# A change to a kernel

A Trainium2 kernel in Tile. Each change is traced through the code before it is run; then its result is given, and at the end why.

## The reference

~~~python
import numpy as np
import jax
import jax.numpy as jnp
def _softmax(x, axis=-1):
    return jax.nn.softmax(x, axis=axis)
def _gelu(x):
    return jax.nn.gelu(x, approximate=True)
def _silu(x):
    return jax.nn.silu(x)
def _sigmoid(x):
    return jax.nn.sigmoid(x)
def _layernorm(x, axis=-1, eps=1e-05):
    m = jnp.mean(x, axis=axis, keepdims=True)
    v = jnp.var(x, axis=axis, keepdims=True)
    return (x - m) / jnp.sqrt(v + eps)
def _scatter_add(tgt, idx, src, axis=0):
    return tgt.at[idx].add(src)
def _segment_sum(src, seg, n):
    return jax.ops.segment_sum(src, seg, n)
kernel_name = 'mk_cond_resid_d2_seqx_r4_6b83bc'
def setup_inputs(seed: int=0):
    np.random.seed(seed)
    _w = jnp.asarray
    def _rec_inputs():
        import jax
        import jax.numpy as jnp
        _rk = jax.random.key(seed)
        x = -0.000125 + 0.9999 * jax.random.normal(jax.random.fold_in(_rk, 1), (16, 256, 256), jnp.float32)
        _lenS = 256 - jax.random.randint(jax.random.fold_in(_rk, 7), (16,), 0, max(1, 256 // 4) + 1, jnp.int32)
        _lenS2 = 256 - jax.random.randint(jax.random.fold_in(_rk, 8), (16,), 0, max(1, 256 // 4) + 1, jnp.int32)
        cond_8 = jax.random.uniform(jax.random.fold_in(_rk, 11), (16, 8), jnp.float32, 0.0, 0.983423)
        return (x, cond_8)
    x, cond_8 = _rec_inputs()
    def _L0_cond_setup():
        import jax, jax.numpy as jnp
        import numpy as np
        B, S, D = (16, 512, 256)
        E, H = (8, 512)
        key = jax.random.key(seed)
        ks = jax.random.split(key, 8)
        scale = 0.02
        x = jax.random.normal(ks[0], (B, S, D), dtype=jnp.float32)
        opcode_onehot = jax.random.uniform(ks[1], (B, E), dtype=jnp.float32)
        W_up = jax.random.normal(ks[2], (E, H, D), dtype=jnp.float32) * scale
        b_up = jnp.zeros((E, H), dtype=jnp.float32)
        W_gate = jax.random.normal(ks[3], (E, H, D), dtype=jnp.float32) * scale
        b_gate = jnp.zeros((E, H), dtype=jnp.float32)
        W_down = jax.random.normal(ks[4], (E, D, H), dtype=jnp.float32) * scale
        b_down = jnp.zeros((E, D), dtype=jnp.float32)
        return {'x': x, 'opcode_onehot': opcode_onehot, 'W_up': W_up, 'b_up': b_up, 'W_gate': W_gate, 'b_gate': b_gate, 'W_down': W_down, 'b_down': b_down}
    _L0_cond_all = _L0_cond_setup()
    _L0_cond_in = {k: v for k, v in _L0_cond_all.items() if k in ('W_up', 'b_up', 'W_gate', 'b_gate', 'W_down', 'b_down')}
    del _L0_cond_all
    def _L1_cond_setup():
        import jax, jax.numpy as jnp
        import numpy as np
        TOP_K = 2
        NUM_MOE_LAYERS = 12
        def _gemma_mlp(x, gate_w, up_w, down_w):
            g = jnp.einsum('bsh,hi->bsi', x, gate_w)
            u = jnp.einsum('bsh,hi->bsi', x, up_w)
            return jnp.einsum('bsi,ih->bsh', jax.nn.gelu(g, approximate=True) * u, down_w)
        key = jax.random.key(seed)
        ks = jax.random.split(key, 8)
        B, S, H, I, E = (32, 64, 256, 1024, 8)
        std = 0.02
        return {'x': jax.random.normal(ks[0], (B, S, H), jnp.float32), 'router_logits': jax.random.normal(ks[1], (B, E), jnp.float32), 'skill_gate': jax.random.normal(ks[2], (E, H, I), jnp.float32) * std, 'skill_up': jax.random.normal(ks[3], (E, H, I), jnp.float32) * std, 'skill_down': jax.random.normal(ks[4], (E, I, H), jnp.float32) * std, 'shared_gate': jax.random.normal(ks[5], (H, I), jnp.float32) * std, 'shared_up': jax.random.normal(ks[6], (H, I), jnp.float32) * std, 'shared_down': jax.random.normal(ks[7], (I, H), jnp.float32) * std}
    _L1_cond_all = _L1_cond_setup()
    _L1_cond_in = {k: v for k, v in _L1_cond_all.items() if k in ('skill_gate', 'skill_up', 'skill_down', 'shared_gate', 'shared_up', 'shared_down')}
    del _L1_cond_all
    return {'x': x, 'cond_8': cond_8, 'L0_cond_W_up': _L0_cond_in['W_up'], 'L0_cond_b_up': _L0_cond_in['b_up'], 'L0_cond_W_gate': _L0_cond_in['W_gate'], 'L0_cond_b_gate': _L0_cond_in['b_gate'], 'L0_cond_W_down': _L0_cond_in['W_down'], 'L0_cond_b_down': _L0_cond_in['b_down'], 'L1_cond_skill_gate': _L1_cond_in['skill_gate'], 'L1_cond_skill_up': _L1_cond_in['skill_up'], 'L1_cond_skill_down': _L1_cond_in['skill_down'], 'L1_cond_shared_gate': _L1_cond_in['shared_gate'], 'L1_cond_shared_up': _L1_cond_in['shared_up'], 'L1_cond_shared_down': _L1_cond_in['shared_down']}
def reference(x, cond_8, L0_cond_W_up, L0_cond_b_up, L0_cond_W_gate, L0_cond_b_gate, L0_cond_W_down, L0_cond_b_down, L1_cond_skill_gate, L1_cond_skill_up, L1_cond_skill_down, L1_cond_shared_gate, L1_cond_shared_up, L1_cond_shared_down):
    import jax
    import jax.numpy as jnp
    def _L0_cond_ref(x, opcode_onehot, W_up, b_up, W_gate, b_gate, W_down, b_down):
        import jax, jax.numpy as jnp
        import numpy as np
        B, S, D = (16, 512, 256)
        E, H = (8, 512)
        expert = jnp.argmax(opcode_onehot, axis=-1)
        wu, bu = (W_up[expert], b_up[expert])
        wg, bg = (W_gate[expert], b_gate[expert])
        wd, bd = (W_down[expert], b_down[expert])
        up = jnp.einsum('bsd,bhd->bsh', x, wu) + bu[:, None, :]
        gate = jnp.einsum('bsd,bhd->bsh', x, wg) + bg[:, None, :]
        hidden = jax.nn.silu(up) * gate
        out = jnp.einsum('bsh,bdh->bsd', hidden, wd) + bd[:, None, :]
        return out
    def _L1_cond_ref(x, router_logits, skill_gate, skill_up, skill_down, shared_gate, shared_up, shared_down):
        import jax, jax.numpy as jnp
        import numpy as np
        TOP_K = 2
        NUM_MOE_LAYERS = 12
        def _gemma_mlp(x, gate_w, up_w, down_w):
            g = jnp.einsum('bsh,hi->bsi', x, gate_w)
            u = jnp.einsum('bsh,hi->bsi', x, up_w)
            return jnp.einsum('bsi,ih->bsh', jax.nn.gelu(g, approximate=True) * u, down_w)
        B = x.shape[0]
        E = skill_gate.shape[0]
        rw = jax.nn.softmax(router_logits.astype(jnp.float32), axis=-1)
        w, sel = jax.lax.top_k(rw, TOP_K)
        w = w / w.sum(axis=-1, keepdims=True)
        w = w.astype(x.dtype)
        scale = 1.0 / NUM_MOE_LAYERS
        w = scale * w + (1.0 - scale) * jax.lax.stop_gradient(w)
        dense_w = jnp.zeros((B, E), x.dtype).at[jnp.arange(B)[:, None], sel].add(w)
        def step(acc, params):
            g, u, d, we = params
            return (acc + we[:, None, None] * _gemma_mlp(x, g, u, d), None)
        out, _ = jax.lax.scan(step, jnp.zeros_like(x), (skill_gate, skill_up, skill_down, dense_w.T))
        out = out + _gemma_mlp(x, shared_gate, shared_up, shared_down)
        return out
    x = x + _L0_cond_ref(x, cond_8, L0_cond_W_up, L0_cond_b_up, L0_cond_W_gate, L0_cond_b_gate, L0_cond_W_down, L0_cond_b_down)
    x = x + _L1_cond_ref(x, cond_8, L1_cond_skill_gate, L1_cond_skill_up, L1_cond_skill_down, L1_cond_shared_gate, L1_cond_shared_up, L1_cond_shared_down)
    return x
_drawn_inputs = setup_inputs
def setup_inputs(seed=0):
    import zlib
    import numpy as np
    out = dict(_drawn_inputs(seed))
    spreads = {'L0_cond_b_up': (0.0, 0.8), 'L0_cond_b_gate': (0.0, 0.8), 'L0_cond_b_down': (0.0, 0.1)}
    factors = {}
    for name, (base, spread) in spreads.items():
        noise = np.random.default_rng([zlib.crc32(name.encode()), seed]).standard_normal(out[name].shape)
        drawn = base * np.exp(spread * noise) if base else spread * noise
        out[name] = jnp.asarray(drawn.astype(out[name].dtype))
    for name, factor in factors.items():
        out[name] = (out[name] * factor).astype(out[name].dtype)
    return out
~~~

## The kernel

This version passes the check below.

~~~python
from contextlib import ExitStack
from functools import partial
import concourse.bass as bass
import concourse.tile as tile
from concourse import mybir
from concourse._compat import with_exitstack
F32 = mybir.dt.float32
I32 = mybir.dt.int32
AF = mybir.ActivationFunctionType
ALU = mybir.AluOpType
AX = mybir.AxisListType
FLT_MAX = 3.4028234663852886e38
B, S, D, E = 16, 256, 256, 8
H0, H1 = 512, 1024
P = 128
KD = D // P
KPS = (H0 // P // 2, H1 // P // 2)
NPR = B // 2
NA = 2 * B
NP1 = (B - 1 - E + 1) // 2
NP2 = (NA - E) // 2
NS1, NS2 = B - 1 - 2 * NP1, NA - 2 * NP2
NF = 5
NB = 3
N2 = 2 * S
QW = 2 * 4 * P
QB = QW + 4
SCALE = 1.0 / 12
SPINS = 5
STEPS = (
    ("X", "A11", "B11"),
    ("Y", "A12", "B21"),
    ("X", "S2", "T2"),
    ("Q", "S1", "nT1"),
    ("X", "nS3", "nT3"),
    ("Y", "A22", "nT4"),
    ("Q", "nS4", "B22"),
)
OPENS = (True, True, False, True, False, True, False)
A_AT = {"A11": 0, "A12": 1, "A21": 2, "A22": 3}
S_AT = {"S1": 0, "S2": 1, "nS3": 2, "nS4": 3}
C11, C21, C12, C22 = range(4)
B_AT = {"B11": 0, "B21": 1, "T2": 2, "B22": 3, "nT1": 4, "nT3": 5, "nT4": 6}
UP, SINGLE_UP = 2, 8
@with_exitstack
def kernel_body(
    ctx: ExitStack,
    tc: tile.TileContext,
    x: bass.AP,
    cond: bass.AP,
    wq0: bass.AP,
    wd0: bass.AP,
    wq1: bass.AP,
    wd1: bass.AP,
    out: bass.AP,
):
    nc = tc.nc
    SP, POOL = mybir.EngineType.SP, mybir.EngineType.Pool
    ENGINES = [SP, POOL, *(getattr(mybir.EngineType, e) for e in ("PE", "DVE", "Activation"))]
    ctx.enter_context(tc.manual_schedule())
    const = ctx.enter_context(tc.tile_pool(name="const", bufs=1))
    dram = ctx.enter_context(tc.tile_pool(name="dram", bufs=1, space=bass.MemoryType.DRAM))
    ps = ctx.enter_context(tc.tile_pool(name="ps", bufs=1, space=bass.MemoryType.PSUM))
    x1d = dram.tile([B, P, KD, S], F32, name="x1d")
    RINGS = {
        "q": (6, QB), "s": (5, QB), "d": (2, 4 * KPS[1] * P), "ds": (2, 4 * KPS[1] * P),
        "c": (2, 8 * S), "bt": (7, 7 * S), "xt": (2, 7 * S), "xs": (2, KD * S), "cp": (6, N2),
        "as": (0, N2), "dz": (5, S), "ys": (3, 4 * S), "z": (1, 4 * S), "bq": (6, 4),
    }
    BANKS = {"X": 2, "Y": 2, "Q": 2, "A": 1, "B": 1}
    rings = {
        tag: [const.tile([P, width], F32, name=f"{tag}{i}") for i in range(n)]
        for tag, (n, width) in RINGS.items()
    }
    rings |= {
        tag: [ps.tile([P, N2], F32, name=f"{tag}{i}") for i in range(n)] for tag, n in BANKS.items()
    }
    turns = {tag: list(range(len(ring))) for tag, ring in rings.items()}
    spare = const.tile([P, 4 * KPS[1] * P], F32, name="spare")
    for i, (tag, at) in enumerate((("xs", 2), ("xs", 3), ("as", 0), ("as", 1))):
        rings[tag].insert(at, spare[:, i * N2 : (i + 1) * N2])
        turns[tag].append(at)
    rings["d"].append(spare)
    HELD = ("s", "d", "bt", "ys", "cp", "dz")
    turns |= {("later", tag): [] for tag in HELD}
    def take(tag, *shape, of=None):
        i = turns[tag].pop(0)
        if tag not in HELD:
            turns[tag].append(i)
        else:
            assert (tag, of) not in turns
            turns[tag, of] = i
        t = rings[tag][i]
        n = 1
        for d in shape:
            n *= d
        t = t[:, :n]
        if len(shape) == 1:
            return t
        names = "abcd"[: len(shape)]
        return t.rearrange(
            f"p ({' '.join(names)}) -> p {' '.join(names)}", **dict(zip(names, shape))
        )
    def when_free(tag, f):
        if turns[tag] and not turns["later", tag]:
            f()
        else:
            turns["later", tag].append(f)
    def give(tag, of):
        turns[tag].append(turns.pop((tag, of)))
        if turns["later", tag]:
            turns["later", tag].pop(0)()
    def bank(tag):
        return take(tag, N2)
    lg0 = const.tile([1, 1, E], F32, name="lg0")
    nc.sync.dma_start(lg0.rearrange("p b e -> p (b e)"), cond[:, :E])
    lg = const.tile([P, B, E], F32, name="lg")
    first_x = take("xs", KD, S)
    nc.sync.dma_start(first_x, x[0])
    nc.sync.dma_start(lg.rearrange("p b e -> p (b e)"), cond.partition_broadcast(P))
    idle = take("cp", N2, of="idle")
    nc.vector.memset(idle, 1.0)
    spin = bank("Y")
    for _ in range(SPINS):
        nc.tensor.matmul(spin, lhsT=idle[:, :P], rhs=idle, start=True, stop=True)
    give("cp", "idle")
    em8 = const.tile([P, E], F32, name="em8")
    for e in range(E):
        nc.vector.memset(em8[:, e : e + 1], float(e - E))
    em8b = em8.unsqueeze(1).to_broadcast([P, B, E])
    num = const.tile([P, NA], F32, name="num")
    for i in range(NA):
        nc.gpsimd.memset(num[:, i : i + 1], float(i))
    def over_experts(t):
        return t.unsqueeze(2).to_broadcast([P, B, E])
    ats = const.tile([P, NA], F32, name="ats")
    made = {}
    steps = [[]]
    class Recorder:
        def __getattr__(self, name):
            return lambda *args: steps[-1].append(partial(getattr(nc.vector, name), *args))
        @staticmethod
        def step():
            steps.append([])
    def step(v):
        if v is not nc.vector:
            v.step()
    def as_index(v, dst, src, shift, most):
        v.tensor_scalar(dst, src, float(shift), float(most), ALU.add, ALU.min)
    def first_largest(v, t, k, at):
        n, b = t.shape[0], t.shape[1]
        m = const.tile([n, b], F32, name=f"m_{k}")
        v.tensor_reduce(m, t, AX.X, ALU.max)
        cand = const.tile([n, b, E], F32, name=f"cand_{k}")
        v.tensor_tensor(cand, t, m.unsqueeze(2).to_broadcast([n, b, E]), ALU.is_equal)
        v.tensor_tensor(
            cand, cand, em8[:n].unsqueeze(1).to_broadcast([n, b, E]), ALU.mult
        )
        v.tensor_reduce(at, cand, AX.X, ALU.min)
        return m
    sq = [take(tag, KD, 2, S, of="sq") for tag in ("z", "ys")]
    def square(i, n):
        return sq[i].rearrange("p c t s -> p (c t s)")[:, : n * n].rearrange("p (i j) -> p i j", i=n)
    def order_of_work(v, n, at, layer):
        tt, red = v.tensor_tensor, v.tensor_reduce
        a, b = square(0, n), square(1, n)
        numn = num[:, :n]
        def rows(t):
            return t.unsqueeze(2).to_broadcast([P, n, n])
        def cols(t):
            return t.unsqueeze(1).to_broadcast([P, n, n])
        def small(name, dt=F32):
            return const.tile([P, n], dt, name=f"{name}_{layer}")
        count, rank, odd, key, pos = map(small, ("count", "rank", "odd", "key", "pos"))
        ri = small("ri", I32)
        tt(b, rows(numn), cols(numn), ALU.is_gt)
        step(v)
        tt(a, rows(at), cols(at), ALU.is_equal)
        step(v)
        red(count, a, AX.X, ALU.add)
        step(v)
        tt(a, a, b, ALU.mult)
        step(v)
        red(rank, a, AX.X, ALU.add)
        step(v)
        v.tensor_copy(ri, rank)
        v.tensor_single_scalar(ri, ri, 1, ALU.bitwise_and)
        v.tensor_copy(odd, ri)
        tt(count, count, rank, ALU.subtract)
        tt(count, count, odd, ALU.add)
        v.tensor_scalar(count, count, 1.0, 4096.0, ALU.is_equal, ALU.mult)
        v.scalar_tensor_tensor(key, at, float(n), numn, ALU.mult, ALU.add)
        tt(key, key, count, ALU.add)
        tt(a, rows(key), cols(key), ALU.is_gt)
        step(v)
        red(pos, a, AX.X, ALU.add)
        step(v)
        tt(a, rows(numn), cols(pos), ALU.is_equal)
        step(v)
        def sorted_(dst, x):
            tt(b, a, x, ALU.mult)
            step(v)
            red(dst, b, AX.X, ALU.add)
            step(v)
        t = small("t")
        sorted_(t, cols(at))
        as_index(v, exs[layer], t, E, E - 1)
        made[layer, "e"] = len(steps)
        i = num[:, :B].unsqueeze(1).unsqueeze(1).to_broadcast([P, n, n // B, B])
        a4, b4 = (q.rearrange("p s (k b) -> p s k b", b=B) for q in (a, b))
        tt(b4, a4, i, ALU.mult)
        step(v)
        red(t, b, AX.X, ALU.add)
        step(v)
        as_index(v, bs[layer], t, 0, B - 1)
        made[layer, "b"] = len(steps)
        red(more, count, AX.X, ALU.add)
        step(v)
        v.tensor_scalar(more, more, -1.0 / (2 * 4096), E / 2, ALU.mult, ALU.add)
        v.tensor_scalar(more_i[layer], more, 0.0, float(MOST[layer]), ALU.max, ALU.min)
        if layer:
            sorted_(wsort, cols(wts.rearrange("p k b -> p (k b)")))
            v.tensor_scalar(nwsort, wsort, -1.0, None, ALU.mult)
    exs = [const.tile([P, n], I32, name=f"exs_{i}") for i, n in enumerate((B, NA))]
    bs = [const.tile([P, n], I32, name=f"bs_{i}") for i, n in enumerate((B, NA))]
    wsort = const.tile([P, NA], F32, name="wsort")
    nwsort = const.tile([P, NA], F32, name="nwsort")
    wts = const.tile([P, 2, B], F32, name="wts")
    more = const.tile([P, 1], F32, name="more")
    MOST = ((NS1 - 1) // 2, NS2 // 2)
    more_i = [const.tile([P, 1], I32, name=f"more_{i}") for i in range(2)]
    at1, at2 = ats[:, :B], ats[:, B:]
    def choices(v):
        tt, red = v.tensor_tensor, v.tensor_reduce
        hot = [const.tile([P, B, E], F32, name=f"hot_{k}") for k in range(2)]
        tt(hot[0], em8b, over_experts(at1), ALU.is_equal)
        step(v)
        lg2 = const.tile([P, B, E], F32, name="lg2")
        v.tensor_scalar(lg2, hot[0], -2.0, 1.0, ALU.mult, ALU.add)
        step(v)
        v.scalar_tensor_tensor(lg2, lg2, FLT_MAX, lg, ALU.mult, ALU.min)
        step(v)
        first_largest(v, lg2, 2, at2)
        step(v)
        tt(hot[1], em8b, over_experts(at2), ALU.is_equal)
        step(v)
        v.tensor_scalar(ats, ats, float(-E), -1.0, ALU.max, ALU.min)
        tot = const.tile([P, B], F32, name="tot")
        red(tot, rw, AX.X, ALU.add)
        step(v)
        v.reciprocal(tot, tot)
        tt(rw, rw, over_experts(tot), ALU.mult)
        step(v)
        for k in range(2):
            tt(hot[k], rw, hot[k], ALU.mult)
            step(v)
            red(wts[:, k, :], hot[k], AX.X, ALU.add)
            step(v)
        den = const.tile([P, B], F32, name="den")
        tt(den, wts[:, 0, :], wts[:, 1, :], ALU.add)
        v.reciprocal(den, den)
        step(v)
        wsc = const.tile([P, 2, B], F32, name="wsc")
        for k in range(2):
            tt(wts[:, k, :], wts[:, k, :], den, ALU.mult)
        v.tensor_scalar(wsc, wts, SCALE, None, ALU.mult)
        v.scalar_tensor_tensor(wts, wts, 1.0 - SCALE, wsc, ALU.mult, ALU.add)
        step(v)
        order_of_work(v, NA, ats, 1)
    at0 = const.tile([1, 1], F32, name="at0")
    idx0 = const.tile([1, 1], I32, name="idx0")
    first_largest(nc.vector, lg0, 0, at0)
    as_index(nc.vector, idx0, at0, E, E - 1)
    def held(t, i, most, engine=SP):
        return nc.values_load(
            t[0:1, i : i + 1],
            engines=[engine],
            min_val=0,
            max_val=most,
            skip_runtime_bounds_check_because="held between 0 and the largest index when it is made",
        )
    class Unit:
        def __init__(self, n, layer, at, batches_at=None):
            self.n, self.layer, self.at, self.batches_at = n, layer, at, batches_at
            self.kp = KPS[layer]
            self.q, self.s = {}, {}
            self.d_from = "s" if layer == 0 and self.width == 1 else "d"
            self.acts = []
        def expert(self):
            if self.at is None:
                return E
            if not hasattr(self, "e"):
                assert not self.layer or line.routed >= made[1, "e"]
                self.e = held(exs[self.layer], self.at, E - 1)
            return self.e
        def batch(self, t, engine=SP):
            if self.batches_at is None:
                assert not self.layer or line.routed >= made[1, "b"]
                return held(bs[self.layer], self.at + t, B - 1, engine)
            at = self.batches_at[t]
            return 0 if at == B - 1 else held(bs[0], at, B - 1, engine)
        def row(self, a, t, engine=SP):
            return a[bass.ds(self.batch(t, engine), 1)].rearrange("b p c s -> (b p) c s")
        def weight(self, t, sign=1):
            v = wsort if sign > 0 else nwsort
            return v[:, self.at + t : self.at + t + 1]
        def load_q(self, j, parts=1, behind=False):
            t = take("q", QB)
            if behind:
                nc.vector.memset(t[:1, 0:1], 0.0)
                nc.gpsimd.memset(t[:1, 1:2], 0.0)
                nc.scalar.activation(t[:1, 2:3], num[:1, :1], AF.Copy)
            w = (wq0, wq1)[self.layer]
            src = w[bass.ds(self.expert(), 1), j].rearrange("e p f -> (e p) f")
            width = src.shape[1]
            cuts = [0, QW // 2, width] if parts == 2 else [0, width]
            for lo, hi in zip(cuts, cuts[1:]):
                nc.sync.dma_start(t[:, lo:hi], src[:, lo:hi])
            self.q[j] = t[:, :QW].rearrange("p (m k h) -> p m k h", m=2, k=4)
            self.bq = getattr(self, "bq", {}) | {j: t[:, QW:]}
        def load_d(self):
            blocks = 4 * self.kp * P
            t = take(self.d_from, QB if self.d_from == "s" else 4 * KPS[1] * P, of=self)
            w = (wd0, wd1)[self.layer]
            src = w[bass.ds(self.expert(), 1)].rearrange("e p f -> (e p) f")
            nc.sync.dma_start(t[:, : src.shape[1]], src)
            self.d = t[:, :blocks].rearrange("p (k j h) -> p k j h", k=4, j=self.kp)
            if not self.layer:
                self.bd = t[:, blocks : blocks + KD]
        def load_x(self):
            src = (x, x1d)[self.layer]
            if self.width == 1:
                t = take("xs", KD, S)
            elif self.layer:
                t = take("xt", 7, S)
            else:
                t = take("bt", 7, S, of=self)
            for i in range(self.width):
                nc.sync.dma_start(t[:, 2 * i : 2 * i + 2, :], self.row(src, i))
            self.xt = t
        def done(self, ys):
            line.results.append((self.layer, lambda: self.send(ys)))
            if self is shared[-2]:
                line.send()
        def send(self, ys):
            for t in range(self.width):
                b = self.batch(t, POOL if self.layer else SP)
                def row(a):
                    return a[bass.ds(b, 1)].rearrange("b p c s -> (b p) c s")
                if self.layer:
                    nc.gpsimd.dma_start(row(out), ys[:, :, t, :], accum_op=ALU.add)
                else:
                    nc.sync.dma_start(row(x1d), ys[:, :, t, :])
                    nc.sync.dma_start(row(out), ys[:, :, t, :])
            if self.layer or self.width == 2:
                give("ys", self)
    class Pair(Unit):
        width, last = 2, False
        first, step = 18, None
        def sums_x(self):
            self.x = {n: self.xt[:, i, :] for n, i in B_AT.items()}
            if not self.layer:
                self.x["T2"] = take("dz", S, of=(self, "T2"))
            self.sums_b(self.xt, self.x["T2"])
        @staticmethod
        def sums_b(t, t2):
            tt = nc.vector.tensor_tensor
            tt(t[:, 4:6, :], t[:, 0:3:2, :], t[:, 2:4, :], ALU.subtract)
            tt(t2, t[:, C22, :], t[:, 4, :], ALU.add)
            tt(t[:, 6, :], t[:, C21, :], t2, ALU.subtract)
        @staticmethod
        def sums_a(a, s):
            tt = nc.gpsimd.tensor_tensor
            tt(s("S1"), a("A21"), a("A22"), ALU.add)
            tt(s("S2"), s("S1"), a("A11"), ALU.subtract)
            tt(s("nS3"), a("A21"), a("A11"), ALU.subtract)
            tt(s("nS4"), s("S2"), a("A12"), ALU.subtract)
        def sums_q(self, j):
            s = take("s", QB, of=(self, j))
            s = s[:, :QW].rearrange("p (m k h) -> p m k h", m=2, k=4)
            q = self.q[j]
            self.sums_a(lambda n: q[:, :, A_AT[n], :], lambda n: s[:, :, S_AT[n], :])
            self.s[j] = s
            if not self.layer:
                b = take("bq", 4)
                nc.gpsimd.tensor_copy(b, self.bq[j])
                self.bq[j] = b
        def sums_d(self):
            s = take("ds", 4, KPS[1], P)
            s = s[:, :, : self.kp]
            d = self.d
            self.sums_a(lambda n: d[:, A_AT[n]], lambda n: s[:, S_AT[n]])
            self.ds = s
        def load_z(self):
            self.z = take("z", KD, 2, S)
            self.stores = [], []
            self.out = [self.row(out, t, e) for t, e in enumerate((SP, mybir.EngineType.Activation))]
            for t in range(2):
                nc.sync.dma_start(self.z[:, :, t, :], self.row(out, t))
        def start(self):
            self.banks, self.copies, self.c = {}, {}, {}
        def copy(self, j, n):
            t = take("cp", N2, of=(self, n, j))
            nc.scalar.activation(t, self.banks["X", j], AF.Copy)
            self.copies[n, j] = t
        def combine(self, j, block, n, tag, op):
            nc.vector.tensor_tensor(
                self.c[j][:, block].rearrange("p m s -> p (m s)"),
                self.copies[n, j], self.banks[tag, j], op,
            )
            if block != C22:
                give("cp", (self, n, j))
        def up(self, j, k):
            tag, a, b = STEPS[k]
            if k == 0:
                self.c[j] = take("c", 4, 2, S)
            if OPENS[k]:
                self.banks[tag, j] = bank(tag)
            for m in range(2):
                nc.tensor.matmul(
                    self.banks[tag, j][:, bass.ts(m, S)],
                    lhsT=self.q[j][:, m, A_AT[a], :] if a in A_AT else self.s[j][:, m, S_AT[a], :],
                    rhs=self.x[b],
                    start=OPENS[k] and m == 0,
                    stop=True,
                    skip_group_check=True,
                )
            if k == 0:
                self.copy(j, "u1")
            elif k == 1:
                self.combine(j, C11, "u1", "Y", ALU.add)
            elif k == 2:
                if not self.layer and j == self.kp - 1:
                    give("dz", (self, "T2"))
                self.copy(j, "u2")
            elif k == 4:
                self.copy(j, "u3")
                self.combine(j, C22, "u3", "Q", ALU.subtract)
            elif k == 5:
                self.combine(j, C21, "u3", "Y", ALU.add)
            elif k == 6:
                self.combine(j, C12, "u2", "Q", ALU.subtract)
                give("s", (self, j))
        def act(self, j):
            t = take("bt", 7, S, of=(self, j))
            u, v = self.c[j][:, :, 0, :], self.c[j][:, :, 1, :]
            if self.layer:
                nc.scalar.activation(u, u, AF.Gelu_apprx_tanh)
                nc.vector.tensor_tensor(t[:, 0:4, :], u, v, ALU.mult)
            else:
                b = self.bq[j]
                for half in range(2):
                    k = slice(half, 4, 2)
                    bu, bg = b[:, half : half + 1], b[:, 2 + half : 3 + half]
                    nc.scalar.activation(u[:, k], u[:, k], AF.Silu, bias=bu)
                    nc.vector.scalar_tensor_tensor(t[:, k], v[:, k], bg, u[:, k], ALU.add, ALU.mult)
            self.acts.append(t)
        def act_sums(self, j):
            t = self.acts[j]
            self.sums_b(t, t[:, 2, :])
        def down(self, k):
            tag, a, b = STEPS[k]
            if k == 0:
                self.ys = take("ys", KD, 2, S, of=self)
            if OPENS[k]:
                self.banks[tag] = bank({"X": "A", "Q": "B", "Y": "Y"}[tag])
            src = self.d[:, A_AT[a]] if a in A_AT else self.ds[:, S_AT[a]]
            d = self.banks[tag][:, :S]
            for j in range(self.kp):
                nc.tensor.matmul(
                    d,
                    lhsT=src[:, j, :],
                    rhs=self.acts[j][:, B_AT[b], :],
                    start=OPENS[k] and j == 0,
                    stop=j == self.kp - 1,
                    skip_group_check=True,
                )
            def early(block):
                c, t = block % 2, block // 2
                e = take("dz", S, of=(self, block))
                self.copies[block] = e
                src = self.banks["X"][:, :S]
                if self.last:
                    nc.vector.tensor_tensor(e, self.z[:, c, t, :], src, ALU.add)
                elif not self.layer:
                    nc.vector.scalar_tensor_tensor(
                        e, src, self.bd[:, c : c + 1], self.xt[:, block, :], ALU.add, ALU.add
                    )
                else:
                    w = 1.0 if self.at is None else self.weight(t)
                    nc.scalar.activation(e, src, AF.Copy, scale=w)
            def late(block, tag, sign):
                c, t = block % 2, block // 2
                e, src = self.copies[block], self.banks[tag][:, :S]
                dst = self.ys[:, c, t, :]
                if self.layer and self.at is not None:
                    nc.vector.scalar_tensor_tensor(
                        dst, src, self.weight(t, sign), e, ALU.mult, ALU.add
                    )
                else:
                    nc.vector.tensor_tensor(dst, e, src, ALU.add if sign > 0 else ALU.subtract)
                if self.last:
                    queue = (nc.sync, nc.scalar)[t]
                    store = queue.dma_start(self.out[t][:, c, :], dst)
                    for other in self.stores[1 - t]:
                        tc.declare_no_dep(store.ins, other.ins, reason="another batch")
                    self.stores[t].append(store)
                give("dz", (self, block))
            if k == 0:
                early(C11)
            elif k == 1:
                late(C11, "Y", 1)
            elif k == 2:
                early(C12)
            elif k == 4:
                early(C22)
                early(C21)
                late(C22, "Q", -1)
            elif k == 5:
                late(C21, "Y", 1)
            elif k == 6:
                late(C12, "Q", -1)
                give("d", self)
                for j in range(self.kp):
                    give("bt", (self, j))
                if not self.layer:
                    give("bt", self)
                if not self.last:
                    self.done(self.ys)
        def run(self, line, among):
            self.start()
            for j in range(self.kp):
                line.quarter(self, j)
                for k in range(6):
                    line.main(UP, lambda j=j, k=k: self.up(j, k))
                line.later(2 * UP, lambda j=j: self.up(j, 6))
                line.later(
                    3 * UP, lambda j=j: when_free("bt", lambda: self.act(j))
                )
                line.later(6 * UP, lambda j=j: self.act_sums(j))
                for f in among[j] if j < len(among) else ():
                    f()
            step = self.step or (6 if self.layer else 3)
            for k in range(7):
                line.later(self.first + step * k, lambda k=k: self.down(k))
    class Single(Unit):
        width, po_bank = 1, "Y"
        def up(self, j):
            other = "Q" if self.layer or j % 2 == 0 else "Y"
            pu = [bank("X"), bank(other)]
            for m, dst in enumerate(pu):
                for half in range(2):
                    for c in range(KD):
                        nc.tensor.matmul(
                            dst[:, bass.ts(half, S)],
                            lhsT=self.q[j][:, m, 2 * half + c, :],
                            rhs=self.xt[:, c, :],
                            start=(c == 0),
                            stop=(c == KD - 1),
                        )
            gel = take("cp", N2, of=(self, "gel"))
            if self.layer:
                act = take("cp", N2, of=(self, j))
                nc.scalar.activation(gel, pu[0], AF.Gelu_apprx_tanh)
                nc.vector.tensor_tensor(act, gel, pu[1], ALU.mult)
            else:
                act = take("as", N2)
                b = self.bq[j]
                for half in range(2):
                    cols = bass.ts(half, S)
                    bu, bg = b[:, half : half + 1], b[:, 2 + half : 3 + half]
                    nc.scalar.activation(gel[:, cols], pu[0][:, cols], AF.Silu, bias=bu)
                    nc.vector.scalar_tensor_tensor(
                        act[:, cols], pu[1][:, cols], bg, gel[:, cols], ALU.add, ALU.mult
                    )
            give("cp", (self, "gel"))
            self.acts.append(act)
        def down(self, j):
            if j == 0:
                self.po = bank(self.po_bank)
            for half in range(2):
                for c in range(KD):
                    nc.tensor.matmul(
                        self.po[:, bass.ts(c, S)],
                        lhsT=self.d[:, 2 * c + half, j, :],
                        rhs=self.acts[j][:, bass.ts(half, S)],
                        start=(j == 0 and half == 0 and c == 0),
                        stop=(j == self.kp - 1 and half == 1),
                        skip_group_check=True,
                    )
            if self.layer:
                give("cp", (self, j))
            if j < self.kp - 1:
                return
            if self.layer:
                give("d", self)
                ys = take("ys", KD, 1, S, of=self)
                nc.scalar.activation(
                    ys.rearrange("p c t s -> p (c t s)"), self.po, AF.Copy, scale=self.weight(0)
                )
                self.done(ys)
            else:
                give("s", self)
                for c in range(KD):
                    xv = self.xt[:, c, :]
                    nc.vector.scalar_tensor_tensor(
                        xv, self.po[:, bass.ts(c, S)], self.bd[:, c : c + 1], xv, ALU.add, ALU.add
                    )
                self.done(self.xt.unsqueeze(2))
        def piece(self, line, j, among=False):
            line.quarter(self, j)
            if among or not self.layer:
                self.up(j)
            else:
                line.main(SINGLE_UP, lambda: self.up(j))
            if self.layer:
                line.later(SINGLE_UP, lambda: self.down(j))
        def ups(self):
            for j in range(self.kp):
                self.piece(line, j)
        def downs(self):
            for j in range(self.kp):
                self.down(j)
    class First(Single):
        def expert(self):
            if not hasattr(self, "e"):
                self.e = held(idx0, 0, E - 1)
            return self.e
        def batch(self, t, engine=SP):
            return 0
    names = iter(range(1000))
    l0_first = First(next(names), 0, B - 1)
    l0_one = Single(next(names), 0, B - 2)
    l0_pairs = [Pair(next(names), 0, 2 * i) for i in range(NP1)]
    l0_more = [Pair(next(names), 0, 2 * NP1 + 2 * i) for i in range(MOST[0])]
    l0_ones = [Single(next(names), 0, 2 * NP1 + i) for i in range(NS1 - 1)]
    l0_one.po_bank = "A"
    shared = [Pair(next(names), 1, None, (2 * i, 2 * i + 1)) for i in range(NPR)]
    pairs = [Pair(next(names), 1, 2 * i) for i in range(NP2)]
    more_pairs = [Pair(next(names), 1, 2 * NP2 + 2 * i) for i in range(MOST[1])]
    ones = [Single(next(names), 1, 2 * NP2 + i) for i in range(NS2)]
    shared[-1].last = True
    shared[-2].step = 7
    units = [l0_pairs[: NP1 - 2], [*pairs, *shared[NF : NPR - NB]]]
    tails = [l0_pairs[NP1 - 2 :], shared[-NB : 1 - NB]]
    among = {
        u: [[] for _ in range(u.kp)] for u in [*l0_pairs, *l0_more, *pairs, *more_pairs, *shared]
    }
    among[l0_pairs[0]][0].append(l0_one.downs)
    everything = [l0_first, l0_one, *l0_ones, *ones, *among]
    def in_order(units):
        order = []
        for u in units:
            for j in range(u.kp):
                order.append((u, j))
                for p in among[u][j] if u.width == 2 else ():
                    one = p.func.__self__ if isinstance(p, partial) else p.__self__
                    if isinstance(p, partial):
                        order.append((one, p.args[1]))
                    elif p == one.ups:
                        order += [(one, i) for i in range(one.kp)]
        return order
    quarters = [(u, j) for u in (l0_first, l0_one) for j in range(u.kp)]
    quarters += in_order(units[0] + tails[0])
    Q_AHEAD, S_AHEAD = 5, 3
    class Line:
        def __init__(self):
            self.clock, self.waiting, self.at, self.results = 0, [], -1, []
            self.routed = 0
        def main(self, time, f):
            f()
            self.clock += time
            self.flush(self.clock)
        def later(self, after, f):
            self.waiting.append((self.clock + after, len(self.waiting), f))
        def flush(self, until):
            while True:
                due = [w for w in self.waiting if w[0] <= until]
                if not due:
                    return
                first = min(due, key=lambda w: w[0])
                self.waiting.remove(first)
                first[2]()
        def ahead(self, i):
            at = dict(enumerate(quarters))
            if i + Q_AHEAD in at:
                u, j = at[i + Q_AHEAD]
                u.load_q(j)
            if i + S_AHEAD in at:
                u, j = at[i + S_AHEAD]
                if u.width == 2:
                    when_free("s", lambda u=u, j=j: u.sums_q(j))
                if j == 0:
                    if u.width == 2 and not u.layer:
                        when_free("bt", u.load_x)
                    else:
                        if u.layer:
                            self.send(0)
                        u.load_x()
            if i + 1 in at:
                u, j = at[i + 1]
                if u.width == 2 and j == 0:
                    u.sums_x()
            if i < 0:
                return
            u, j = at[i]
            pair0 = u.width == 2 and not u.layer
            if j == pair0 and u is not l0_first:
                when_free(u.d_from, u.load_d)
            if pair0 and j:
                self.later(12, u.sums_d)
            elif u.width == 2 and j == 2:
                u.sums_d()
            if u is shared[-1] and j == 2:
                u.load_z()
        def quarter(self, unit, j):
            self.at += 1
            assert quarters[self.at] == (unit, j)
            self.ahead(self.at)
            self.send()
            for layer in range(2):
                u = units[layer][-1]
                if (unit, j) == (u, u.kp - 2):
                    self.announce(layer)
            for _ in range(self.routes(unit, j)):
                self.route()
        def announce(self, layer):
            n = MOST[layer] + 1
            self.arm = nc.values_load(
                more_i[layer][0:1, 0:1],
                min_val=0,
                max_val=n - 1,
                skip_runtime_bounds_check_because="held between 0 and the largest",
            )
            self.hint = tc.switch_hint(dict.fromkeys(ENGINES, self.arm), n)
        def routes(self, unit, j):
            if not unit.layer:
                return {2: 5, 3: 2}.get(self.at, 0)
            return int(j < 3)
        def route(self):
            if self.routed < len(steps):
                for f in steps[self.routed]:
                    f()
                self.routed += 1
        def send(self, upto=1):
            for layer, f in self.results:
                if layer <= upto:
                    f()
            self.results = [(layer, f) for layer, f in self.results if layer > upto]
    line = Line()
    l0_first.xt = first_x
    for j in range(l0_first.kp):
        l0_first.load_q(j, 2)
    l0_first.load_d()
    m1 = first_largest(nc.vector, lg, 1, at1)
    rw = const.tile([P, B, E], F32, name="rw")
    nc.vector.tensor_tensor(rw, lg, over_experts(m1), ALU.subtract)
    nc.scalar.activation(rw, rw, AF.Exp)
    sort1 = const.tile([P, B], F32, name="sort1")
    nc.vector.tensor_scalar(sort1, at1, float(-E), -1.0, ALU.max, ALU.min)
    nc.vector.memset(sort1[:, 0:1], 0.0)
    order_of_work(nc.vector, B, sort1, 0)
    choices(Recorder())
    steps.append([partial(give, "ys", "sq")])
    for j in range(2):
        l0_one.load_q(j)
    l0_one.load_x()
    l0_pairs[0].load_q(0)
    line.at = 0
    l0_first.up(0)
    line.ahead(0)
    for _ in range(6):
        line.route()
    line.at = 1
    l0_first.up(1)
    line.ahead(1)
    l0_first.downs()
    l0_one.ups()
    def run(units):
        for u in units:
            if u.width == 2:
                u.run(line, among[u])
            else:
                for j in range(u.kp):
                    u.piece(line, j)
    def copied(d):
        return {k: v.copy() if isinstance(v, (list, dict)) else v for k, v in d.items()}
    def arms(layer):
        objects = [turns, *(vars(u) for u in (line, *everything))]
        entry = [copied(o) for o in objects]
        order = quarters.copy()
        for k in tc.Switch(line.arm, MOST[layer] + 1, hint=line.hint):
            for o, d in zip(objects, entry):
                o.clear()
                o.update(copied(d))
            quarters[:] = order
            yield k
    def follow(common, units):
        quarters[common - 4 :] = in_order(units)
        u, j = quarters[common]
        u.load_q(j, behind=True)
    run(units[0])
    for k in arms(0):
        common = len(quarters)
        mid = [*tails[0]]
        for i, u in enumerate(shared[:NF]):
            mid.append(u)
            if i < k:
                mid.append(l0_more[i])
                u.step = 4
        places = [a for u in mid for a in among[u]]
        for a in places:
            a.clear()
        pieces = [p for u in l0_ones[2 * k :] for p in (u.ups, u.downs)]
        for a, p in zip(places[3:], pieces):
            a.append(p)
        follow(common, [*mid, *units[1], *tails[1]])
        run([*mid, *units[1]])
        while line.routed < len(steps):
            line.route()
        for k in arms(1):
            common = len(quarters)
            left = ones[2 * k :]
            rest = [*tails[1], *left[:-1], *more_pairs[:k], *shared[1 - NB :]]
            turns["xs"], turns["d"] = [0, 1], [*turns["d"], 2]
            for u in rest:
                among[u] = [[] for _ in range(u.kp)]
            if left:
                host = rest[len(left)]
                for j in range(host.kp):
                    among[host][j].append(partial(left[-1].piece, line, j, among=True))
                left[-1].po_bank, left[0].po_bank = "A", "B"
                shared[-NB].first = 24
            follow(common, rest)
            run(rest)
            line.flush(1 << 30)
            line.send()
def kernel(**inputs):
    import numpy as np
    import concourse.bacc as bacc
    from concourse.bass_utils import run_bass_kernel_spmd
    a = {k: np.asarray(v) for k, v in inputs.items()}
    def with_shared(w, s):
        return np.concatenate([a[w], a[s][None]], axis=0)
    def quarters(ws, kp):
        w = np.stack(ws)
        w = w.reshape(2, -1, KD, P, 2, kp, P).transpose(1, 5, 3, 0, 4, 2, 6)
        return w.reshape(-1, kp, P, QW)
    def downs(w, kp):
        w = w.reshape(-1, 2, kp, P, KD, P).transpose(0, 3, 4, 1, 2, 5)
        return w.reshape(-1, P, 4 * kp * P)
    bq = np.stack([a["L0_cond_b_up"], a["L0_cond_b_gate"]]).reshape(2, E, 2, KPS[0], P)
    bq = bq.transpose(1, 3, 4, 0, 2).reshape(E, KPS[0], P, 4)
    up0, gate0, down0 = (np.swapaxes(a[f"L0_cond_W_{n}"], 1, 2) for n in ("up", "gate", "down"))
    bd = a["L0_cond_b_down"].reshape(E, KD, P).transpose(0, 2, 1)
    wq1 = quarters(
        [
            with_shared("L1_cond_skill_gate", "L1_cond_shared_gate"),
            with_shared("L1_cond_skill_up", "L1_cond_shared_up"),
        ],
        KPS[1],
    )
    wd1 = with_shared("L1_cond_skill_down", "L1_cond_shared_down")
    x = a["x"].reshape(B, S, KD, P).transpose(0, 3, 2, 1)
    arrays = {
        "x_dram": x,
        "cond_dram": a["cond_8"].reshape(1, B * E),
        "wq0_dram": np.concatenate([quarters([up0, gate0], KPS[0]), bq], axis=-1),
        "wd0_dram": np.concatenate([downs(down0, KPS[0]), bd], axis=-1),
        "wq1_dram": wq1,
        "wd1_dram": downs(wd1, KPS[1]),
    }
    arrays = {k: np.ascontiguousarray(v) for k, v in arrays.items()}
    nc = bacc.Bacc("TRN2", target_bir_lowering=False, num_devices=1)
    args = [
        nc.dram_tensor(k, v.shape, mybir.dt.from_np(v.dtype), kind="ExternalInput").ap()
        for k, v in arrays.items()
    ]
    args.append(nc.dram_tensor("out_dram", (B, P, KD, S), F32, kind="ExternalOutput").ap())
    with tile.TileContext(nc) as tc:
        kernel_body(tc, *args)
    r = run_bass_kernel_spmd(nc, [arrays], core_ids=[0])
    y = r.results[0]["out_dram"]
    return np.ascontiguousarray(y.transpose(0, 3, 2, 1)).reshape(B, S, D)
~~~

## The check

Each version is built for the chip and then run in the instruction-level simulator with its race detector on. The run must end, and the outputs must be finite and agree with the reference within bounds. A version can fail by a data race, a semaphore race, a deadlock, NaN or inf, wrong values, a read of memory that it has not written, or a refusal by the build. The simulator fills memory that was never written with NaN and refuses most reads of bytes that still belong to an earlier tile. Tile gives a tile its slot at its first write; tiles of one tag take their slots in the order in which the code first writes them, while other ready work may be reordered; a deadlock over slots is found when the kernel is built.

## Change 1, to the kernel above

~~~diff
--- before.py
+++ after.py
@@ -62,6 +62,8 @@
     dram = ctx.enter_context(tc.tile_pool(name="dram", bufs=1, space=bass.MemoryType.DRAM))
     ps = ctx.enter_context(tc.tile_pool(name="ps", bufs=1, space=bass.MemoryType.PSUM))
     x1d = dram.tile([B, P, KD, S], F32, name="x1d")
+    qsums = [dram.tile([P, QW], F32, name=f"qsums{j}") for j in range(KPS[1])]
+    dsums = dram.tile([P, 4 * KPS[1] * P], F32, name="dsums")
     RINGS = {
         "q": (6, QB), "s": (5, QB), "d": (2, 4 * KPS[1] * P), "ds": (2, 4 * KPS[1] * P),
         "c": (2, 8 * S), "bt": (7, 7 * S), "xt": (2, 7 * S), "xs": (2, KD * S), "cp": (6, N2),
@@ -357,17 +359,23 @@
     class Pair(Unit):
         width, last = 2, False
         first, step = 18, None
-        def sums_x(self):
+        def sums_x(self, spread):
             self.x = {n: self.xt[:, i, :] for n, i in B_AT.items()}
             if not self.layer:
                 self.x["T2"] = take("dz", S, of=(self, "T2"))
-            self.sums_b(self.xt, self.x["T2"])
+            for i, f in enumerate(self.sums_b(self.xt, self.x["T2"])):
+                if spread:
+                    line.later(2 + 4 * i, f)
+                else:
+                    f()
         @staticmethod
         def sums_b(t, t2):
             tt = nc.vector.tensor_tensor
-            tt(t[:, 4:6, :], t[:, 0:3:2, :], t[:, 2:4, :], ALU.subtract)
-            tt(t2, t[:, C22, :], t[:, 4, :], ALU.add)
-            tt(t[:, 6, :], t[:, C21, :], t2, ALU.subtract)
+            return (
+                lambda: tt(t[:, 4:6, :], t[:, 0:3:2, :], t[:, 2:4, :], ALU.subtract),
+                lambda: tt(t2, t[:, C22, :], t[:, 4, :], ALU.add),
+                lambda: tt(t[:, 6, :], t[:, C21, :], t2, ALU.subtract),
+            )
         @staticmethod
         def sums_a(a, s):
             tt = nc.gpsimd.tensor_tensor
@@ -377,20 +385,31 @@
             tt(s("nS4"), s("S2"), a("A12"), ALU.subtract)
         def sums_q(self, j):
             s = take("s", QB, of=(self, j))
-            s = s[:, :QW].rearrange("p (m k h) -> p m k h", m=2, k=4)
+            flat = s[:, :QW]
+            s = flat.rearrange("p (m k h) -> p m k h", m=2, k=4)
+            self.s[j] = s
+            if self.at is None and self is not shared[0]:
+                nc.sync.dma_start(flat, qsums[j])
+                return
             q = self.q[j]
             self.sums_a(lambda n: q[:, :, A_AT[n], :], lambda n: s[:, :, S_AT[n], :])
-            self.s[j] = s
+            if self is shared[0]:
+                nc.gpsimd.dma_start(qsums[j], flat)
             if not self.layer:
                 b = take("bq", 4)
                 nc.gpsimd.tensor_copy(b, self.bq[j])
                 self.bq[j] = b
         def sums_d(self):
             s = take("ds", 4, KPS[1], P)
-            s = s[:, :, : self.kp]
-            d = self.d
+            self.ds = s[:, :, : self.kp]
+            flat = s.rearrange("p k j h -> p (k j h)")
+            if self.at is None and self is not shared[0]:
+                nc.sync.dma_start(flat, dsums)
+                return
+            d, s = self.d, self.ds
             self.sums_a(lambda n: d[:, A_AT[n]], lambda n: s[:, S_AT[n]])
-            self.ds = s
+            if self is shared[0]:
+                nc.gpsimd.dma_start(dsums, flat)
         def load_z(self):
             self.z = take("z", KD, 2, S)
             self.stores = [], []
@@ -457,7 +476,8 @@
             self.acts.append(t)
         def act_sums(self, j):
             t = self.acts[j]
-            self.sums_b(t, t[:, 2, :])
+            for f in self.sums_b(t, t[:, 2, :]):
+                f()
         def down(self, k):
             tag, a, b = STEPS[k]
             if k == 0:
@@ -700,7 +720,7 @@
             if i + 1 in at:
                 u, j = at[i + 1]
                 if u.width == 2 and j == 0:
-                    u.sums_x()
+                    u.sums_x(i > 1 and at[i][0].width == 2)
             if i < 0:
                 return
             u, j = at[i]
@@ -795,18 +815,19 @@
                 o.update(copied(d))
             quarters[:] = order
             yield k
-    def follow(common, units):
-        quarters[common - 4 :] = in_order(units)
-        u, j = quarters[common]
-        u.load_q(j, behind=True)
+    def follow(units, behind=True):
+        known, start = len(quarters), line.at + 1
+        quarters[start:] = in_order(units)
+        if known == start + Q_AHEAD - 1:
+            u, j = quarters[known]
+            u.load_q(j, behind=behind)
     run(units[0])
     for k in arms(0):
-        common = len(quarters)
-        mid = [*tails[0]]
+        mid, further = [*tails[0]], l0_more[:k]
         for i, u in enumerate(shared[:NF]):
             mid.append(u)
-            if i < k:
-                mid.append(l0_more[i])
+            if i < len(further):
+                mid.append(further[i])
                 u.step = 4
         places = [a for u in mid for a in among[u]]
         for a in places:
@@ -814,12 +835,11 @@
         pieces = [p for u in l0_ones[2 * k :] for p in (u.ups, u.downs)]
         for a, p in zip(places[3:], pieces):
             a.append(p)
-        follow(common, [*mid, *units[1], *tails[1]])
+        follow([*mid, *units[1], *tails[1]], behind=False)
         run([*mid, *units[1]])
         while line.routed < len(steps):
             line.route()
         for k in arms(1):
-            common = len(quarters)
             left = ones[2 * k :]
             rest = [*tails[1], *left[:-1], *more_pairs[:k], *shared[1 - NB :]]
             turns["xs"], turns["d"] = [0, 1], [*turns["d"], 2]
@@ -831,7 +851,7 @@
                     among[host][j].append(partial(left[-1].piece, line, j, among=True))
                 left[-1].po_bank, left[0].po_bank = "A", "B"
                 shared[-NB].first = 24
-            follow(common, rest)
+            follow(rest)
             run(rest)
             line.flush(1 << 30)
             line.send()
~~~

### Trace

1. The diff, hunk by hunk.
 - Four DRAM tiles `qsums0..3` of [128, 1024] and one `dsums` of [128, 2048] are added.
 - `sums_b` returns three lambdas, and `sums_x(spread)` runs them at once or through `line.later(2 + 4 * i, f)`.
 - `sums_q` and `sums_d`: `shared[0]` computes its sums and stores them from the Pool queue. Every other shared unit loads them on the SP queue into an `s` or `ds` slot.
 - `act_sums` runs the three lambdas at once.
 - `ahead` passes `i > 1 and at[i][0].width == 2`.
 - `follow` derives its cut from `line.at + 1`, loads only if `known == start + Q_AHEAD - 1`, and takes `behind`. The first switch passes False.
 - `further` replaces the `l0_more` index. `common` is gone.

2. Constants. KPS = (2, 4), NP1 = 4, NP2 = 12, NS1 = 7, NS2 = 8, NPR = 8 and MOST = (3, 4). `units[0]` is two layer-0 pairs and `tails[0]` the other two. `shared[NF : NPR - NB]` is `shared[5:5]`, which is empty. `tails[1]` is `shared[5]`.

3. Are the stored sums the right values for the other shared units? A unit with `at is None` has `expert()` return E, so all eight load the same weights, `wq1[E, j]` and `wd1[E]`. `sums_a` reads only those weights. `qsums[j]` depends on j alone, with j from 0 to 3 and KPS[1] = 4 tiles. Other layer-1 pairs have an integer `at` and still compute. The values match.

4. Who writes `qsums[j]` before the first read? Shared units enter `quarters` only inside `arms(0)`. `mid` holds the two layer-0 pairs, then `shared[0]`, perhaps `l0_more[0]`, then `shared[1]`. `sums_q` goes through `when_free("s", ...)`, whose list is first in, first out, and a later call may not overtake while the list is non-empty. So `shared[0]`'s four stores are written in the code before `shared[1]`'s first load, for k = 0 and for k = 3 alike. Every arm of the first switch contains its own stores. The nested arms with `shared[5..7]` come after them. The writer exists on every path.

5. Is the store complete before the load? The Trainium skill's DMA page says that neither a queue nor an engine orders a DMA that reads what an earlier one wrote; a completion semaphore is needed. Here `qsums[j]` and `dsums` are tiles of the `dram` pool, so the write by `nc.gpsimd.dma_start(qsums[j], flat)` and the read by `nc.sync.dma_start(flat, qsums[j])` are tracked accesses of one tile, and the wait is generated. `x1d` is a tile of the same pool. The Pool compute that writes `s` precedes the store through the same tracking, which also covers partitions served by different cores.

6. Does the load cover all bytes that are read? For `s`, the load fills `s[:, :1024]`, and matmuls read m < 2, k < 4, h < 128, which is exactly 1024 columns. For `ds`, 4 * 4 * 128 = 2048 columns are stored and loaded; `self.ds` is `s[:, :, :4]`, the whole of it. At layer 0 with kp = 2, `flat` is made but not used, so the unwritten half is not read. The rearrange of contiguous dimensions is valid.

7. Reuse of `s` and `ds` slots. The SP load must wait for the PE readers of the previous holder, and `shared[0]`'s store must finish before its slot is rewritten. `s` is given back at `up(j, 6)`, after the readers have been emitted, and the static tile's history includes the Pool DMA. Both hazards are tracked. All dependencies point backward in program order, so SP waiting on a Pool store makes no cycle: that store waits for Pool sums and for a q load already earlier on SP.

8. Does a spread sum arrive before its use? `ahead(i)` runs at clock T. The pair in quarter i then executes six `main(UP, ...)`, reaching T+2 through T+12. Due times are T+2, T+6 and T+10, so the lambdas run after k = 0, 2 and 4. The next unit's `up(0, 0)` comes after T+12. Order among the three is kept: blocks 4 and 5 first, then T2, then block 6. At layer 1, T2 is block 2 of `xt`, overwritten only after block 4 and block 5 have read it.

9. Could quarter i be a pair while its mains do not follow? If singles are hosted in `among`, quarter i+1 is a single and `sums_x` is not reached there. At the single's last quarter, `at[i][0].width` is 1, so the sums run at once. At i = 3 the current unit is `l0_one`, again immediate. In the nested arm the hosted piece (one, 3) comes between the host and the next pair, also immediate. No pending lambda crosses a switch, since all three have run by the last main of the quarter.

10. Does the delay hurt storage? `take("dz", ...)` for T2 stays at its old moment, and its `give` at `up(kp-1, 2)` is after the lambdas. `xt` has two slots. The next load to this unit's slot comes after its own ups. Layer-0 `early` reads blocks 0 to 3 of `self.xt`, which the sums do not alter. This place is clean.

11. The `follow` arithmetic. Quarters start as 2 + 2 + 4 + 4 = 12. After `run(units[0])`, `line.at` is 7, so start = 8 and known = 12. The test 12 == 8 + 4 holds, and quarter 12 is loaded, which `ahead(7)` could not reach. The cut `quarters[8:]` equals the old `common - 4`. At the second switch, `tails[1]` contributes 4 quarters, so known = start + 4 again. `arms` restores both `line` and `quarters` before each body, so later arms compute the same numbers.

12. Is `behind=True` needed for order in the first switch? It wrote three scratch elements of the new q slot, which the DMA then overwrote. Quarter 12 takes slot 0, last used by quarter 6. That quarter's last q read is `up(0, 5)`, and its Pool sums are older still; both are earlier accesses of this ring tile. The DMA's wait comes from those accesses, not from the removed memsets.

13. First writes inside a switch arm. `qsums` and `dsums` are first written inside an arm. `xt0` and `xt1` do the same, being first written by layer-1 `load_x`. Each DRAM name has one tile. Names resolve: `line` and `shared` exist before the first `sums_q` or `sums_x`. DMA between DRAM and SBUF in F32, with no cast, is legal on both queues.

14. Weighing. No step leads to a fault. The riskiest access is the SP load of `qsums[j]` after the Pool store across nested arms. It is closed by both being accesses of one DRAM tile, with `shared[0]` ahead of all other shared units in `mid`. What remains is behaviour of the builder with DRAM tiles first written in an arm. The forecast is a pass.

Verdict before the run: it passes the check (chance of passing: 85 in 100).

### Result

The version passed the check. It also gave the right result on a Trainium2 chip.

## Why change 1 passed

A near version produced NaN or inf:

~~~text
NonfiniteError: x1d_65 has 65536 nan elements, 100%
~~~

From that version to this one:

~~~diff
--- before.py
+++ after.py
@@ -663,5 +663,5 @@
     shared[-2].step = 7
     units = [l0_pairs[: NP1 - 2], [*pairs, *shared[NF : NPR - NB]]]
-    tails = [[l0_pairs[NP1 - 2], shared[0]], shared[-NB : 1 - NB]]
+    tails = [l0_pairs[NP1 - 2 :], shared[-NB : 1 - NB]]
     among = {
         u: [[] for _ in range(u.kp)] for u in [*l0_pairs, *l0_more, *pairs, *more_pairs, *shared]
@@ -816,13 +816,13 @@
             quarters[:] = order
             yield k
-    def follow(units):
+    def follow(units, behind=True):
         known, start = len(quarters), line.at + 1
         quarters[start:] = in_order(units)
         if known == start + Q_AHEAD - 1:
             u, j = quarters[known]
-            u.load_q(j, behind=True)
+            u.load_q(j, behind=behind)
     run(units[0])
     for k in arms(0):
-        mid, further = [l0_pairs[-2]], [l0_pairs[-1], *l0_more[:k]]
+        mid, further = [*tails[0]], l0_more[:k]
         for i, u in enumerate(shared[:NF]):
             mid.append(u)
@@ -834,7 +834,7 @@
             a.clear()
         pieces = [p for u in l0_ones[2 * k :] for p in (u.ups, u.downs)]
-        for a, p in zip(places[8:], pieces):
+        for a, p in zip(places[3:], pieces):
             a.append(p)
-        follow([*mid, *units[1], *tails[1]])
+        follow([*mid, *units[1], *tails[1]], behind=False)
         run([*mid, *units[1]])
         while line.routed < len(steps):
~~~

The tightest read is `shared[0]`'s load of `x1d`. It covers sorted positions 0 and 1, which the first layer-0 pair writes. Call the clock at the end of that pair's `run` T. Its last `down` is due at T + 18 + 3*6 = T+36, and only then does `done` queue the stores.

Here `tails = [l0_pairs[NP1 - 2 :], ...]` puts two more layer-0 pairs first, so `shared[0]` starts at quarter 12 at the earliest (arm 3, with no singles). `ahead(9)` loads it at clock T+36. `main` has already flushed due work with `w[0] <= until`, and `self.send(0)` stands just before `u.load_x()`. The stores are therefore emitted first, with no clock to spare. In arms 0 to 2 a hosted single adds two quarters.

The near version's `[l0_pairs[NP1 - 2], shared[0]]` puts `shared[0]` at quarter 10. `ahead(7)` then loads it at T+12, 24 units before the results exist. Its message fits: 65536 is 128 * 2 * 256, one whole batch row of `x1d`, never written; the unit is likely `shared[0]`. Tracking orders a read only behind writes already emitted, as the code and message show.

The near arm 3 would also load the first routed pair at +12 after the last extra pair, whose results come at +36 (not run). In the passing order that load falls at +60.

The trace in hindsight. The outcome was right, but the closest risk was not examined: no step times the layer-0 stores to `x1d` against the layer-1 `load_x`. Steps 3 to 7 soundly close the new `qsums` and `dsums` accesses, and steps 8 and 9 the spread sums. Step 11 counts 12 quarters and start 8 correctly, but does not carry them on to `ahead(9)` and T+36.



Step 14 names the `qsums[j]` load as riskiest; the near run points to the order in `mid` and `tails` instead. Its open doubt, DRAM tiles first written inside a switch arm, is settled for the build and for the arms that the check's inputs took, on the simulator and on the chip. The other arms are not run.

To carry over. When a change reorders units in a software pipeline with look-ahead loads and delayed results, compute for each consumer the clock at which its load is emitted and the clock at which its producer's store is emitted, in every switch arm; tracking cannot order a read behind a store not yet issued.
